# A change to a kernel

A Trainium2 kernel in raw Bass. Each change is traced through the code before it is run; then its result is given, and at the end why.

## The inputs

The reference program's inputs, by name, type and shape:

~~~text
L0_attn_hidden_states: float32 [2, 1024, 512]
L0_attn_Wq: float32 [4096, 512]
L0_attn_Wk: float32 [1024, 512]
L0_attn_Wv: float32 [1024, 512]
L0_attn_Wo: float32 [512, 4096]
L0_ffn_Wq: float32 [64, 512]
L0_ffn_Wr: float32 [48, 64]
L0_ffn_aux_keys: float32 [128, 64]
L0_ffn_aux_values: float32 [128, 512]
L0_ffn_Wvd: float32 [32, 512]
L0_ffn_Wvu: float32 [512, 32]
L0_ffn_Wu1: float32 [128, 512]
L0_ffn_bu1: float32 [128]
L0_ffn_Wu2: float32 [1, 128]
L0_ffn_bu2: float32 [1]
L0_ffn_gate_w1: float32 []
L0_ffn_gate_bias: float32 []
L0_ffn_log_rel: float32 [128]
L1_attn_Wq: float32 [512, 512]
L1_attn_Wk: float32 [512, 128]
L1_attn_Wv: float32 [512, 128]
L1_attn_Wo: float32 [512, 512]
L1_ffn_W: float32 [512, 512]
L1_ffn_bias: float32 [512]
L1_ffn_A: float32 [16, 16, 512]
L1_ffn_Bf: float32 [16, 512, 16]
L1_ffn_coeffs: float32 [16]
L1_ffn_scales: float32 [16]
~~~

## The kernel

This version passes the check below. Parts that the changes do not touch are left out, as marked.

~~~python
from contextlib import ExitStack
import numpy as np
import concourse.bass as bass
from concourse import mybir
F = mybir.dt.float32
R = mybir.dt.float32r
BF = mybir.dt.bfloat16
ALU = mybir.AluOpType
ACT = mybir.ActivationFunctionType
AX = mybir.AxisListType
P = 128
B, S, E = 2, 1024, 512
NT = S // P
EC = E // P
H0, KV0, D0 = 32, 8, 128
GQ = H0 // KV0
KV1, D1 = 8, 16
NSLOT, BOT, RDIM, VB, TOPK = 128, 64, 48, 32, 8
LN_EPS = 1e-5
# ... lines 20 to 23 left out
CQ = 2 * P
HALF = S // 2
# ... lines 26 to 35 left out
def build(nc, a, out):
    ctx = ExitStack()
    with ctx:
        def sbuf(stack, name, shape, dt=F):
            return stack.enter_context(nc.sbuf_tensor(name, shape, dt))
        def sem(name):
            return ctx.enter_context(nc.semaphore(name))
# ... lines 43 to 47 left out
        bu1_c = sbuf(ctx, "bu1_c", [P, 1])
        wu2_c = sbuf(ctx, "wu2_c", [P, 1])
        scal_b = sbuf(ctx, "scal_b", [P, 4])
# ... lines 51 to 53 left out
        router = sbuf(ctx, "router", [P, 2 * P])
        auxvu = sbuf(ctx, "auxvu", [P, E])
        mv0 = sbuf(ctx, "mv0", [P, B * NT, 2])
        rstd0 = sbuf(ctx, "rstd0", [P, B * NT])
        half_norm = sbuf(ctx, "half_norm", [P, B * NT])
        cs1 = sbuf(ctx, "cs1", [P, NT, 2 * D1])
        xts = ExitStack()
        with xts:
            xT_hi = sbuf(xts, "xT_hi", [P, EC, S], R)
            xT_lo = sbuf(xts, "xT_lo", [P, EC, S], R)
        xgs = ExitStack()
        with xgs:
            x_s = sbuf(xgs, "x_s", [P, NT - 1, E])
            g_s = sbuf(xgs, "g_s", [P, NT - 1, E])
        p1 = sbuf(ctx, "p1", [P, 3, GQ, 512])
        sumT = sbuf(ctx, "sumT", [P, 2, S])
        acc = sbuf(ctx, "acc", [P, NT, E])
# ... lines 71 to 73 left out
        psum = ctx.enter_context(nc.psum_tensor("psum", [P, 8, 512], F))
        g0_dram = nc.dram_tensor("g0_scratch", [B * S, E], F, kind="Internal").ap()
# ... lines 76 to 101 stand in the diff
            sinT = sbuf(phx, "sinT", [P, S])
            raw = sbuf(phx, "raw", [P, HALF])
            swp = sbuf(phx, "swp", [P, HALF])
            q_f = sbuf(phx, "q_f", [P, HALF])
            k_f = sbuf(phx, "k_f", [P, S])
            wq_hi = sbuf(phx, "wq_hi", [P, GQ, 512], R)
            wq_lo = sbuf(phx, "wq_lo", [P, GQ, 512], R)
# ... lines 109 to 114 stand in the diff
            qT_lo = sbuf(phx, "qT_lo", [P, GQ, S], R)
            pha = ExitStack()
            with pha:
# ... lines 118 to 120 left out
                queryT = sbuf(pha, "queryT", [P, S])
                zb = sbuf(pha, "zb", [P, S])
                zt = sbuf(pha, "zt", [P, S])
# ... lines 124 to 128 left out
                ex_a = sbuf(pha, "ex_a", [P, NT, E])
                above = sbuf(pha, "above", [P, 1520])
                xn = sbuf(pha, "xn", [P, NT, E])
            phb = ExitStack()
# ... lines 133 to 144 left out
        with phd:
            phc = ExitStack()
            with phc:
# ... lines 148 to 153 left out
                g_last = sbuf(phc, "g_last", [P, E])
            kT1 = sbuf(phd, "kT1", [P, 3, S], R)
            wo1 = sbuf(phd, "wo1", [P, EC, E])
            qTa = sbuf(phd, "qTa", [P, NP1, S], R)
            qTb = sbuf(phd, "qTb", [P, 2 * NP1, S], R)
            nm1 = sbuf(phd, "nm1", [P, 2, 2, 2, NT])
            nmn = sbuf(phd, "nmn", [P, 2, NT, 2])
            rc1 = sbuf(phd, "rc1", [P, 2 * GQ * S // P])
            junk = sbuf(phd, "junk", [P, 4, 512], BF)
            o_st = sbuf(phd, "o_st", [P, 2, 512])
            y_sb = sbuf(phd, "y_sb", [P, NY, E])
            gx = sbuf(phd, "gx", [P, NT, E])
            q1 = sbuf(phd, "q1", [P, NT, E])
            k1 = sbuf(phd, "k1", [P, NT, KV1 * D1])
            bias_b = sbuf(phd, "bias_b", [P, E])
# ... lines 169 to 171 left out
            ctxT = sbuf(phd, "ctxT", [P, EC, S])
            ra = sbuf(phd, "ra", [P, QK1])
            rb = sbuf(phd, "rb", [P, QK1])
# ... lines 175 to 181 stand in the diff
            "g0_ready", "g0_stored",
            "tabs_loaded", "w_loaded0", "w_loaded1", "w_hi_done", "w_ready", "prep_psum", "raw_ready", "swapped", "roped",
# ... lines 184 to 202 left out
        def hilo(pe, dst, lhs, rhs, start=True, stop=True):
# ... lines 204 to 265 left out
        def staged(n, kind):
            src = w_st[:, n % 2, :]
# ... lines 268 to 287 left out
        NKM, NQM = 3, 4
# ... lines 289 to 307 left out
        def ring_orders():
# ... lines 309 to 311 left out
            for g in range(NQ1):
                for c in range(CH):
                    gn, cn = ahead(g, c)
                    if gn < NQ1:
                        kr += [("S", gn, cn, j) for j in range(GQ)]
                    q = qm_turn(g, c)
                    if q:
                        qr += [("S", q[0], q[1], q[2] + j) for j in range(GQ)]
# ... lines 320 to 333 left out
        block = ctx.enter_context(nc.Block())
# ... lines 335 to 357 stand in the diff
                I0, L0 = NI * b, NL * b
# ... lines 359 to 371 left out
                for k in range(NY):
# ... lines 373 to 381 stand in the diff
                load_item(6)
                sp.wait_ge(s["g0_ready"], b + 1)
                g0b = g0_dram.rearrange("(b t p) e -> b p t e", b=B, p=P)[b, :, :, :]
                sp.dma_start(g0b, xn[:]).then_inc(s["g0_stored"], 16)
# ... lines 386 to 398 left out
                for h in range(2):
                    cs = slice(2 * h, 2 * h + 2)
# ... lines 401 to 406 left out
                sp.dma_start(bias_b[:], a["bias1"].partition_broadcast(P)[:, 0, :]).then_inc(s["bias_loaded"], 16)
# ... lines 408 to 413 left out
                for g in range(NQ1):
                    for half in range(2):
# ... lines 416 to 419 left out
                        cols = slice(512 * half, 512 * half + 512)
# ... lines 421 to 448 left out
            for k in range(NY):
                sp.wait_ge(s[f"y_stored{k}"], ONE + 4 * NT * B)
            sp.wait_ge(s["g0_stored"], 16 * B)
        @block.gpsimd
        def _(pool):
            give_credit(pool, "gpsimd")
            pool.memset(router[:], 0.0).then_inc(s["consts"], 1)
# ... lines 456 to 458 left out
            pool.memset(pr_ones[:], 1.0)
            pool.memset(ones[:], 1.0)
            pool.drain()
# ... lines 462 to 470 left out
            pool.affine_select(out=row64[:], in_=row64[:], compare_op=ALU.not_equal, fill=1.0, base=-BOT,
                               pattern=[[0, 1]], channel_multiplier=1)
# ... lines 473 to 480 stand in the diff
                    _, kind, _, j = ITEMS[n]
# ... lines 482 to 484 left out
                def rope(n):
                    _, kind, g, j, half = LUMPS[n]
                    cols = slice(HALF * half, HALF * half + HALF)
                    pool.wait_ge(s["raw_ready"], L0 + n + 1)
                    if kind == "k":
                        need(pool, "k_ready", 2 * (KV0 * b + g))
                        dst = k_f[:, cols]
                    else:
                        need(pool, "q_ready", Q0 + Q_ORDER[g, j, half])
                        dst = q_f[:]
                    pool.tensor_tensor(dst, raw[:], cosT[:, cols], ALU.mult).then_inc(s["cos_mul"], 1)
                    pool.wait_ge(s["swapped"], 32 * (L0 + n + 1))
                    pool.tensor_tensor(swp[:], swp[:], sinT[:, cols], ALU.mult).then_inc(s["rope_mul"], 1)
                    pool.wait_ge(s["rope_mul"], L0 + n + 1)
                    pool.tensor_tensor(dst, dst, swp[:], ALU.add).then_inc(s["roped"], 1)
                def q_rest(n):
                    _, _, g, j, half = LUMPS[n]
                    cols = slice(HALF * half, HALF * half + HALF)
# ... lines 503 to 510 stand in the diff
                        .then_inc(s["xn_ready"], 1)
                split_lo(0)
                pool.wait_ge(s["wa_hi_done"], b + 1)
# ... lines 514 to 519 stand in the diff
                rope(1)
                split_lo(4)
# ... lines 522 to 531 left out
                def residual(t):
                    pool.wait_ge(s["oproj_evac"], NU * (b + 1) - NT + t + 1)
                    pool.tensor_tensor(acc[:, t, :], acc[:, t, :], g_s[:, t, :], ALU.mult).then_inc(s["x1_mul"], 1)
                    pool.wait_ge(s["x1_mul"], (NT - 1) * b + t + 1)
                    pool.tensor_tensor(acc[:, t, :], acc[:, t, :], x_s[:, t, :], ALU.add).then_inc(s["x1_sum"], 1)
                def w1_split(n):
                    c, cols = n // 2, slice(W1_STEP * (n % 2), W1_STEP * (n % 2) + W1_STEP)
                    if n % 4 == 0:
                        pool.wait_ge(s[f"w1_loaded{n // 4}"], 32 * (b + 1))
                    pool.tensor_copy(w1_hi[:, c, cols], w1_f[:, c, cols]).then_inc(s["w1_hi_done"], 1)
# ... lines 542 to 544 left out
                def rstd1(lo, hi):
                    pool.wait_ge(s["x1_stats"], NT * b + hi)
                    pool.tensor_tensor(rs1[:, lo:hi], rs1[:, lo:hi], minus_half[:, 0:hi - lo], ALU.pow).then_inc(s["x1_rstd"], 1)
# ... lines 548 to 567 left out
                def k_stack(g, ts, done):
                    n = ts.stop - ts.start
                    src = k1[:].rearrange("p t (g d) -> p t g d", d=D1)[:, ts, g, :]
                    dst = k_st[:, g % 2, ts, :, :]
# ... lines 572 to 575 left out
                    pool.drain()
# ... lines 577 to 580 left out
                def q_parts(g, ts):
                    src = q1[:].rearrange("p t (g j d) -> p t g j d", j=GQ, d=D1)[:, ts, g, :, :]
                    return src, q_st[:, g % 2, ts, :, :]
                def q_stack_hi(g, ts):
                    src, dst = q_parts(g, ts)
# ... lines 586 to 588 left out
                def q_stack_lo(g, ts, done):
                    src, dst = q_parts(g, ts)
                    pool.drain()
# ... lines 592 to 594 left out
                def mask_diagonal(g, c):
                    pool.wait_ge(s["km_exp"], NKR * b + K_RING["S", g, c, GQ - 1] + 1)
# ... lines 597 to 600 left out
                def max_rows(g, p):
# ... lines 602 to 604 left out
                    pool.drain()
                    pool.tensor_scalar(nmn[:, p, :, :], m, -1.0, None, ALU.mult)
                    pool.drain()
                    pool.tensor_copy(heads[:, :, :, MX], nmn[:, p, :, :])
                    pool.drain()
                    pool.tensor_tensor(heads[:, :, :, MX + 1], nmn[:, p, :, :], heads[:, :, :, MX].bitcast(F), ALU.subtract)\
                        .then_inc(s["nm_ready"], 1)
                def normalize(n):
                    pool.wait_ge(s["recip_spread"], 16 * 2 * GQ * (NPR * b + n + 1))
                    for half in range(2):
                        cols = slice(512 * half, 512 * half + 512)
# ... lines 616 to 651 left out
        @block.tensor
        def _(pe):
# ... lines 654 to 677 stand in the diff
                    pe.wait_ge(s["xn_ready"], base + t + 1)
                    pe.wait_ge(s["xT_lo_done"], ONE + base + max(t - 1, 0))
                    for c in range(EC):
                        last = pe.matmul(bank(t % 2)[:, c * P:(c + 1) * P], src[:, t, c * P:(c + 1) * P], ident[:],
# ... lines 682 to 686 left out
                M, O, TA, TB = 7, 6, 4, 5
# ... lines 688 to 691 left out
                def lump(n):
# ... lines 693 to 696 left out
                    for c in range(EC):
                        last = hilo(pe, bank(M), (w[0][:, c * P:(c + 1) * P], w[1][:, c * P:(c + 1) * P]),
                                    xT(c, HALF * half, HALF * half + HALF), c == 0, c == EC - 1)
                    last.then_inc(s["prep_psum"], 1)
                    m_user[0] = (s["raw_ready"], L0 + n + 1)
                for t in range(NT):
# ... lines 703 to 708 stand in the diff
                    for c in range(EC):
                        last = hilo(pe, bank(4 + h), (wa_hi[:, c, P:2 * P], wa_lo[:, c, P:2 * P]),
# ... lines 711 to 714 left out
                pe.wait_ge(s["query_done"], 2 * (b + 1))
                for t in range(NT):
# ... lines 717 to 722 stand in the diff
                                    xT(c, 512 * h, 512 * h + 512), c == 0, c == EC - 1)
# ... lines 724 to 726 left out
                for t in range(NT):
                    last = pe.matmul(psum[:, 2 + t // 4, (t % 4) * P:(t % 4 + 1) * P], sc[:, t, :], ident[:],
# ... lines 729 to 734 stand in the diff
                lump(3)
                pe.wait_ge(s["eT_done"], b + 1)
                def aux(t):
                    if t >= 4:
                        pe.wait_ge(s["g0_lin"], ONE + NT * b + t - 3)
                    pe.matmul(bank(2 + t % 4), eT[:, t, :], auxvu[:], start=True, stop=True).then_inc(s["aux_psum"], 1)
# ... lines 741 to 746 left out
                def scores(t):
# ... lines 748 to 755 left out
                    for bi, part in enumerate((slots[0:4], slots[4:])):
# ... lines 757 to 760 left out
                        dst = psum[:, 2 * (t % 2) + bi, 0:n * P]
# ... lines 762 to 852 left out
                def stack_T(x):
# ... lines 854 to 868 left out
                    for i in range(4):
                        t = 4 * half + i
                        src = k_st[:, g % 2, t, :, :] if what == "K" else q_st[:, g % 2, t, 2 * p:2 * p + 2, :]
# ... lines 872 to 893 left out
                def pv1(g, c):
                    i, q0, w = k_chunks()[c]
                    half = q0 // 512
                    if c in DIAG:
                        pe.wait_ge(s["p_masked"], len(DIAG) * (NQ1 * b + g) + DIAG.index(c) + 1)
                    else:
                        pe.wait_ge(s["km_exp"], K0 + K_RING["S", g, c, GQ - 1] + 1)
                    if i == 0:
                        pe.wait_ge(s["pv1_evac"], ONE + P0 + 2 * g + half)
                    at = q0 - 512 * half
                    for j in range(GQ):
                        last = pe.matmul(psum[VS * j:VS * (j + 1), Y1, at:at + w], v_st[:, i, g, :], p1[:, c % 3, j, 0:w],
                                         start=(i == 0), stop=(i == 4 * half + 3))
                    if i == 4 * half + 3:
                        last.then_inc(s["pv1_psum"], 1)
# ... lines 909 to 946 left out
                for g in range(NQ1):
                    for c in range(CH):
# ... lines 949 to 957 left out
                        for j in range(GQ):
                            if nxt[0] < NQ1:
# ... lines 960 to 968 stand in the diff
                    for t in range(YT, NT):
                        y_part(t, c)
        @block.scalar
        def _(act):
# ... lines 973 to 984 stand in the diff
                def hi_of(t, base):
                    act.wait_ge(s["xT_psum"], base + t + 1)
                    act.activation(xT_hi[:, :, t * P:(t + 1) * P], psum[:, t % 2, :].rearrange("p (c n) -> p c n", c=EC),
                                   ACT.Copy).then_inc(s["xT_hi_done"], 1)
                I0, L0, Q0, N0, C0, U0 = NI * b, NL * b, NQ * b, NS * b, NC * b, NU * b
                M, O, TA, TB = 7, 6, 4, 5
                def w_hi(n):
# ... lines 992 to 1003 left out
                    act.activation(w_slot(kind, j)[0], staged(n, kind), ACT.Copy).then_inc(s["w_hi_done"], 1)
                def raw_copy(n):
# ... lines 1006 to 1008 left out
                    act.activation(raw[:], psum[:, M, :], ACT.Copy).then_inc(s["raw_ready"], 1)
                def q_hi(n):
# ... lines 1011 to 1013 left out
                    act.activation(qT_hi[:, j, HALF * half:HALF * half + HALF], q_f[:], ACT.Copy).then_inc(s["q_hi_done"], 1)
                def k_hi(g, copy):
                    act.wait_ge(s["roped"], L0 + LUMP_OF["k", g, 0, 1] + 1)
                    need(act, "scores_ready", N0 + TG * g)
# ... lines 1018 to 1025 stand in the diff
                    if t == 1:
                        act.wait_ge(s["y_ready"], ONE + NT * b)
                        w_hi(0)
                    if t == 3:
                        act.wait_ge(s["wa_loaded"], 16 * (b + 1))
                        act.activation(wa_hi[:], wa_f[:], ACT.Copy).then_inc(s["wa_hi_done"], 1)
                    if t in (5, 6):
                        w_hi(t - 4)
# ... lines 1034 to 1039 stand in the diff
                                          psum[:, bk, :].rearrange("p (t k n) -> p t k n", t=2, k=2)[:, :, 0, :], ACT.Copy)
                last.then_inc(s["sc_done"], 1)
                w_hi(4)
                for h in range(2):
                    cols = slice(512 * h, 512 * h + 512)
                    act.wait_ge(s["z_psum"], 2 * b + h + 1)
# ... lines 1046 to 1051 stand in the diff
                for t in range(NT):
                    last = act.activation(sc[:, t, :], rep[:, t, :], ACT.Exp, bias=sma[:, 6, t:t + 1])
# ... lines 1054 to 1057 left out
                act.activation(eT[:].rearrange("p t n -> p (t n)"),
                               psum[:, 2:4, :].rearrange("p a n -> p (a n)"), ACT.Copy).then_inc(s["eT_done"], 1)
# ... lines 1060 to 1064 left out
                for t in range(NT):
                    act.wait_ge(s["g0_lin"], ONE + NT * b + t + 1)
                    act.activation(ex_a[:, t, :], xn[:, t, :], ACT.Tanh, scale=0.5).then_inc(s["g0_exp"], 1)
# ... lines 1068 to 1074 left out
                def exp(t):
                    act.wait_ge(s["negmax_ready"], N0 + t + 1)
                    need(act, "t_full", 2 * (N0 + t - 2))
                    act.activation(probs[:, t % 3, :], psum[:, 2 * (t % 2):2 * (t % 2) + 2, :]
                                   .rearrange("p a n -> p (a n)")[:, 0:KEYS], ACT.Exp, bias=stat[:, 0, t % 4:t % 4 + 1],
                                   accum_out=stat[:, 1, t % 4:t % 4 + 1]).then_inc(s["exp_done"], 1)
# ... lines 1081 to 1091 left out
                def o_hi(c):
                    act.wait_ge(s["pv_done"], C0 + c + 1)
                    need(act, "oproj_psum", U0 + c // 2)
                    cols = slice(CQ * (c % 2), CQ * (c % 2) + CQ)
                    act.activation(oT_hi[:, cols], psum[:, O, cols], ACT.Copy).then_inc(s["o_hi_done"], 1)
# ... lines 1097 to 1143 left out
                def stack_evac(x):
                    what, g, p, half = x
                    cols = slice(512 * half, 512 * half + 512)
                    dst = {"K": kT1[:, g % 3, cols], "T1": qTa[:, p, cols], "T2": qTb[:, 2 * (g % 2) + p, cols]}[what]
                    n = K_RING[x]
                    act.wait_ge(s["km_psum"], K0 + n + 1)
                    act.activation(dst, psum[:, KM + n % NKM, :], ACT.Copy).then_inc(s["km_exp"], 1)
# ... lines 1151 to 1155 left out
                def out_evac(g, half):
                    act.wait_ge(s["pv1_psum"], P0 + 2 * g + half + 1)
                    act.wait_ge(s[f"o_moved{half}"], moved(b, g))
                    act.activation(o_st[:, half, :], psum[:, Y1, :], ACT.Copy).then_inc(s["pv1_evac"], 1)
# ... lines 1160 to 1177 left out
        def _(dve):
            give_credit(dve, "vector")
# ... lines 1180 to 1224 stand in the diff
                    dve.tensor_tensor(xT_lo[:, :, t * P:(t + 1) * P], psum[:, t % 2, :].rearrange("p (c n) -> p c n", c=EC),
                                      xT_hi[:, :, t * P:(t + 1) * P].bitcast(F), ALU.subtract).then_inc(s["xT_lo_done"], 1)
                I0, L0, Q0, N0, C0, U0 = NI * b, NL * b, NQ * b, NS * b, NC * b, NU * b
                M, O, TA, TB = 7, 6, 4, 5
                def k_lo(g, copy):
                    n = 2 * (KV0 * b + g) + copy
                    dve.wait_ge(s["k_hi_done"], n + 1)
# ... lines 1232 to 1257 stand in the diff
                dve.drain()
                for t in range(NT):
                    dve.match_replace(rep[:, t, :], top8[:, t, :], sc[:, t, :], -3.0e38)
                dve.drain()
                dve.tensor_tensor(rep[:], rep[:], sc[:], ALU.is_equal)
                dve.drain()
                for i, bk in enumerate((0, 1, 4, 5)):
                    dve.scalar_tensor_tensor(rep[:, 2 * i:2 * i + 2, :], rep[:, 2 * i:2 * i + 2, :], NEG,
                                             psum[:, bk, :].rearrange("p (t k n) -> p t k n", t=2, k=2)[:, :, 1, :],
                                             ALU.mult, ALU.add)
                dve.drain()
                dve.tensor_reduce(mx, rep[:], AX.X, ALU.max, negate=True).then_inc(s["att_in"], 1)
                dve.wait_ge(s["z_ready"], 2 * (b + 1))
                dve.tensor_scalar(zt[:], zt[:], GELU_A, 1.0, ALU.mult, ALU.add)
                dve.drain()
                dve.tensor_tensor(zt[:], zt[:], zb[:], ALU.mult).then_inc(s["gelu_in"], 1)
                dve.wait_ge(s["att_exp"], b + 1)
                dve.tensor_reduce(ssum, sc[:], AX.X, ALU.add)
                dve.wait_ge(s["gelu_exp"], b + 1)
                dve.scalar_tensor_tensor(zt[:], zt[:], 1.0, zb[:], ALU.add, ALU.mult).then_inc(s["gelu_out"], 1)
                k_lo(0, 0)
                dve.wait_ge(s["learned_psum"], b + 1)
                dve.tensor_scalar(sig, psum[:, O, 0:NT], 0.5, scal_b[:, 0:1], ALU.mult, ALU.add).then_inc(s["gate_in"], 1)
                dve.drain()
# ... lines 1282 to 1285 left out
                dve.drain()
                dve.tensor_tensor(u, u, hn, ALU.add)
                dve.drain()
                dve.tensor_scalar(u, u, 0.0, 5.0, ALU.max, ALU.min)
                dve.drain()
                dve.tensor_scalar(u, u, 0.5, 1.0 / 1.5, ALU.subtract, ALU.mult)
                dve.drain()
                dve.tensor_scalar(u, u, 0.0, 1.0, ALU.max, ALU.min)
                dve.drain()
                dve.tensor_scalar(u, u, scal_b[:, 1:2], scal_b[:, 2:3], ALU.mult, ALU.add).then_inc(s["gate_in"], 1)
                dve.wait_ge(s["gate_exp"], 2 * b + 2)
                dve.tensor_scalar(gate, u, 0.5, 0.5, ALU.mult, ALU.add)
                dve.drain()
                dve.tensor_scalar(tmp, gate, 0.05, None, ALU.is_ge)
                dve.drain()
                dve.tensor_tensor(gate, gate, tmp, ALU.mult)
                dve.drain()
                dve.tensor_tensor(coef, coef, gate, ALU.mult)
                dve.drain()
# ... lines 1305 to 1309 left out
                for t in range(NT):
                    dve.wait_ge(s["aux_psum"], NT * b + t + 1)
                    dve.scalar_tensor_tensor(xn[:, t, :], psum[:, 2 + t % 4, :], coef[:, t:t + 1], xn[:, t, :],
                                             ALU.mult, ALU.add).then_inc(s["g0_lin"], 1)
# ... lines 1314 to 1317 left out
                dve.drain()
                def negmax(t):
# ... lines 1320 to 1323 left out
                    dve.tensor_tensor(sl, sl, m, ALU.add).then_inc(s["masked"], 1)
# ... lines 1325 to 1328 left out
                def recip(t):
                    dve.wait_ge(s["exp_done"], N0 + t + 1)
                    dve.reciprocal(stat[:, 2, t % 4:t % 4 + 1], stat[:, 1, t % 4:t % 4 + 1]).then_inc(s["recip_ready"], 1)
                def t_lo(t):
                    for k in range(2):
                        n = 4 - k
                        dve.wait_ge(s["t_hi_done"], 2 * (N0 + t) + k + 1)
                        dst = (slice(None), (t // 2) % 2, slice(4 * k, 4 * k + n), slice((t % 2) * P, (t % 2 + 1) * P))
                        dve.tensor_tensor(pT_lo[dst], psum[:, TA + k, 0:n * P].rearrange("p (k n) -> p k n", k=n),
                                          pT_hi[dst].bitcast(F), ALU.subtract).then_inc(s["t_evac"], 1)
                def o_lo(c):
                    dve.wait_ge(s["o_hi_done"], C0 + c + 1)
                    cols = slice(CQ * (c % 2), CQ * (c % 2) + CQ)
                    dve.tensor_tensor(oT_lo[:, cols], psum[:, O, cols], oT_hi[:, cols].bitcast(F), ALU.subtract)\
                        .then_inc(s["o_lo_done"], 1)
                def v_lo_of(p):
                    for f in range(V_FILLS):
                        dve.wait_ge(s["v_hi_done"], V_FILLS * (KV0 // 2 * b + p) + f + 1)
                        sl = (slice(None), slice(2 * f, 2 * f + 2), slice(None))
                        dve.scalar_tensor_tensor(v_lo[sl], psum[:, M if f % 2 == 0 else O, :].rearrange("p (k n) -> p k n", k=2), 0.5,
                                          v_hi[sl].bitcast(F), ALU.mult, ALU.subtract).then_inc(s["v_evac"], 1)
# ... lines 1350 to 1356 left out
                def stats1(t):
                    dve.bn_stats(st1[:, t, :], acc[:, t, :])
                    dve.drain()
                    dve.bn_aggr(mv1[:, t, :], st1[:, t, :])
                    dve.drain()
                    dve.tensor_scalar(rs1[:, t:t + 1], mv1[:, t, 1:2], LN_EPS, None, ALU.add).then_inc(s["x1_stats"], 1)
                def xn1(t):
                    if t in (0, 4, 6, 7):
                        dve.wait_ge(s["x1_rstd"], 4 * b + (0, 4, 6, 7).index(t) + 1)
                    dve.tensor_scalar(gx[:, t, :], acc[:, t, :], mv1[:, t, 0:1], rs1[:, t:t + 1],
                                      ALU.subtract, ALU.mult).then_inc(s["xn_ready"], 1)
# ... lines 1368 to 1391 left out
                dve.drain()
# ... lines 1393 to 1397 left out
                dve.drain()
                dve.wait_ge(s["xx_loaded"], 32 * (b + 1))
                dve.tensor_tensor(end, end, x_last[:], ALU.add)
                dve.drain()
                stats1(NT - 1)
                def qkv_out(u):
# ... lines 1404 to 1415 left out
                    dve.drain()
                    dve.tensor_tensor(q1[:, u, :], ra[:, 0:E], rb[:, 0:E], ALU.add)
                    dve.tensor_tensor(k1[:, u, :], ra[:, E:QK1], rb[:, E:QK1], ALU.add).then_inc(s["qkv_evac"], 1)
# ... lines 1419 to 1421 left out
                    dve.tensor_tensor(g_lin[:, u % 2, :], psum[:, 6 + u % 2, :], bias_b[:], ALU.add).then_inc(s["ffn_lin"], 1)
                def silu(u):
                    dve.wait_ge(s["ffn_exp"], NT * b + u + 1)
                    dve.scalar_tensor_tensor(gx[:, u, :], g_exp[:, u % 2, :], 1.0, g_lin[:, u % 2, :],
                                             ALU.add, ALU.mult).then_inc(s["ffn_done"], 1)
# ... lines 1427 to 1435 left out
                dve.drain()
# ... lines 1437 to 1442 left out
                def maximum(g, p, e):
# ... lines 1444 to 1448 left out
                    src, dst = psum[:, QM + n % NQM, 0:w], nm1[:, p, h, k0 // 512, i:i + 1]
# ... lines 1450 to 1455 left out
                def max_rows(g, p):
                    dve.wait_ge(s["qm_max"], Q1 + Q_RING["S", g, p, 2 * CH - 1] + 1)
                    dve.tensor_tensor(nm1[:, p, :, 0, 4:NT], nm1[:, p, :, 0, 4:NT], nm1[:, p, :, 1, 4:NT], ALU.max)\
                        .then_inc(s["nm_max"], 1)
                def sum_recip(n):
                    dve.wait_ge(s["sums_in"], 16 * (NPR * b + n + 1))
                    dve.reciprocal(rc1[:], rc1[:]).then_inc(s["recip1"], 1)
                def divide_half(n, half):
                    cols = slice(512 * half, 512 * half + 512)
# ... lines 1465 to 1467 left out
                    dve.drain()
# ... lines 1469 to 1490 left out
                for t in range(NT):
# ... lines 1492 to 1498 left out
                    dve.drain()
                    dve.tensor_tensor(y_sb[:, t % NY, :], y_sb[:, t % NY, :], acc[:, t, :], ALU.add).then_inc(s["y_ready"], 1)
def tables():
# ... lines 1502 to 1510 left out
    cs1 = np.concatenate([np.cos(f1), np.cos(f1), -np.sin(f1), np.sin(f1)], 1) * r1
    cs1 = cs1.reshape(NT, P, 2 * D1).transpose(1, 0, 2)
# ... lines 1513 to 1519 left out
def layouts(i):
# ... lines 1521 to 1523 left out
    scal = np.zeros((1, 4), np.float32)
    scal[0, 0], scal[0, 1], scal[0, 2] = i["L0_ffn_bu2"][0], i["L0_ffn_gate_w1"], i["L0_ffn_gate_bias"]
# ... lines 1526 to 1560 left out
~~~

## The check

Each version is built for the chip and then run in the instruction-level simulator with its race detector on. The run must end, and the outputs must be finite and agree with the reference within bounds. A version can fail by a data race, a semaphore race, a deadlock, NaN or inf, wrong values, a read of memory that it has not written, or a refusal by the build. The simulator fills memory that was never written with NaN and refuses most reads of bytes that still belong to an earlier tile.

## Change 1, to the kernel above

~~~diff
--- before.py
+++ after.py
@@ -76,26 +76,6 @@
         sums_dram = nc.dram_tensor("sums_scratch", [B, KV1 // 2, 2 * GQ, S], F, kind="Internal").ap()
         recip_dram = nc.dram_tensor("recip_scratch", [B, KV1 // 2, 2 * GQ, S], F, kind="Internal").ap()
         weff_dram = nc.dram_tensor("weff_scratch", [P, EC * E], F, kind="Internal").ap()
-        pre = ExitStack()
-        with pre:
-            pr_keysT = sbuf(pre, "pr_keysT", [P, P])
-            pr_wr = sbuf(pre, "pr_wr", [P, P])
-            pr_wrT = sbuf(pre, "pr_wrT", [P, P])
-            pr_rkT = sbuf(pre, "pr_rkT", [P, P])
-            pr_avT = sbuf(pre, "pr_avT", [P, EC, P])
-            pr_wvdT = sbuf(pre, "pr_wvdT", [P, EC, P])
-            pr_wvuT = sbuf(pre, "pr_wvuT", [P, E])
-            pr_avd = sbuf(pre, "pr_avd", [P, P])
-            pr_a = sbuf(pre, "pr_a", [P, 2, E])
-            pr_b = sbuf(pre, "pr_b", [P, 2, E])
-            pr_w = sbuf(pre, "pr_w", [P, EC, E])
-            pr_cs = sbuf(pre, "pr_cs", [P, 2, 2])
-            pr_mix = sbuf(pre, "pr_mix", [P, 2])
-            pr_x = sbuf(pre, "pr_x", [P, B * NT, E])
-            pr_st = sbuf(pre, "pr_st", [P, B * NT, 6])
-            pr_sm = sbuf(pre, "pr_sm", [P, 8 * B * NT])
-            pr_mh = sbuf(pre, "pr_mh", [P, B * NT])
-            pr_ones = sbuf(pre, "pr_ones", [P, P])
         phx = ExitStack()
         with phx:
             cosT = sbuf(phx, "cosT", [P, S])
@@ -109,6 +89,26 @@
             wkv_hi = sbuf(phx, "wkv_hi", [P, EC, 2 * D0], R)
             wkv_lo = sbuf(phx, "wkv_lo", [P, EC, 2 * D0], R)
             w_st = sbuf(phx, "w_st", [P, 2, 512])
+            pre = ExitStack()
+            with pre:
+                pr_keysT = sbuf(pre, "pr_keysT", [P, P])
+                pr_wr = sbuf(pre, "pr_wr", [P, P])
+                pr_wrT = sbuf(pre, "pr_wrT", [P, P])
+                pr_rkT = sbuf(pre, "pr_rkT", [P, P])
+                pr_avT = sbuf(pre, "pr_avT", [P, EC, P])
+                pr_wvdT = sbuf(pre, "pr_wvdT", [P, EC, P])
+                pr_wvuT = sbuf(pre, "pr_wvuT", [P, E])
+                pr_avd = sbuf(pre, "pr_avd", [P, P])
+                pr_a = sbuf(pre, "pr_a", [P, 2, E])
+                pr_b = sbuf(pre, "pr_b", [P, 2, E])
+                pr_w = sbuf(pre, "pr_w", [P, EC, E])
+                pr_cs = sbuf(pre, "pr_cs", [P, 2, 2])
+                pr_mix = sbuf(pre, "pr_mix", [P, 2])
+                pr_x = sbuf(pre, "pr_x", [P, NT, E])
+                pr_st = sbuf(pre, "pr_st", [P, B * NT, 6])
+                pr_sm = sbuf(pre, "pr_sm", [P, 8 * B * NT])
+                pr_mh = sbuf(pre, "pr_mh", [P, B * NT])
+                pr_ones = sbuf(pre, "pr_ones", [P, P])
             kT_hi = sbuf(phx, "kT_hi", [P, 2, KEYS], R)
             kT_lo = sbuf(phx, "kT_lo", [P, 2, KEYS], R)
             qT_hi = sbuf(phx, "qT_hi", [P, GQ, S], R)
@@ -175,7 +175,7 @@
             g_lin = sbuf(phd, "g_lin", [P, 2, E])
             g_exp = sbuf(phd, "g_exp", [P, 2, E])
         s = {n: sem(n) for n in (
-            "consts", "pro_loaded", "pro_x", "pro_mm", "pro_evac", "pro_act", "pro_stats", "pro_pow", "pro_weff",
+            "consts", "pro_loaded", "pro_x", "pro_var", "pro_mm", "pro_evac", "pro_act", "pro_stats", "pro_pow", "pro_weff",
             "x_loaded", "wa_loaded", "wa_hi_done", "wa_lo_done", "xn_ready", "xT_psum", "xT_hi_done", "xT_lo_done",
             "z_psum", "z_ready", "gelu_in", "gelu_out", "learned_psum", "gelu_exp", "query_psum", "query_done", "router_psum", "sc_done", "gate_in",
             "gate_exp", "att_in", "att_exp", "eT_psum", "eT_done", "aux_psum", "g0_lin", "g0_exp",
@@ -335,23 +335,23 @@
         @block.sync
         def _(sp):
             give_credit(sp, "sync")
-            x_view = a["x"].rearrange("(t p) e -> p t e", p=P)
-            sp.dma_start(pr_x[:], x_view).then_inc(s["pro_x"], 16)
-            pro = [(pr_keysT[:], a["keysT"]), (pr_wr[:], a["wr"]), (pr_wrT[:], a["wrT"]),
-                   (pr_avT[:], a["avT"]), (pr_wvdT[:], a["wvdT"]), (pr_wvuT[:], a["wvuT"]),
-                   (pr_a[:], a["lora_a"]), (pr_b[:], a["lora_b"]), (pr_w[:], a["w_ffn1"]), (pr_cs[:], a["mix"]),
-                   (cs1[:], a["cs1"]),
-                   (bu1_c[:], a["bu1"]), (wu2_c[:], a["wu2"]),
-                   (scal_b[:], a["scal"].partition_broadcast(P)[:, 0, :])]
-            for dst, src in pro:
-                sp.dma_start(dst, src).then_inc(s["pro_loaded"], 16)
-            sp.wait_ge(s["consts"], 1)
-            sp.dma_start(router[BOT:BOT + 1, 0:P], a["log_rel"]).then_inc(s["pro_loaded"], 16)
-            sp.dma_start(router[BOT:BOT + 1, P:2 * P], a["log_rel"]).then_inc(s["pro_loaded"], 16)
-            sp.wait_ge(s["pro_evac"], 4 + EC)
-            sp.dma_start(weff_dram, pr_w[:].rearrange("p c e -> p (c e)")).then_inc(s["pro_weff"], 16)
-            sp.wait_ge(s["pro_weff"], 16)
-            sp.wait_ge(s["pro_stats"], 5)
+            x0 = a["x3"][0, :, :].rearrange("(t p) e -> p t e", p=P)
+            for k in range(2):
+                sp.dma_start(xn[:, 4 * k:4 * k + 4, :], x0[:, 4 * k:4 * k + 4, :]).then_inc(s["pro_x"], 16)
+            def prologue_loads():
+                pro = [(pr_keysT[:], a["keysT"]), (pr_wr[:], a["wr"]), (pr_wrT[:], a["wrT"]),
+                       (pr_avT[:], a["avT"]), (pr_wvdT[:], a["wvdT"]), (pr_wvuT[:], a["wvuT"]),
+                       (pr_cs[:], a["mix"]),
+                       (pr_a[:], a["lora_a"]), (pr_b[:], a["lora_b"]), (pr_w[:], a["w_ffn1"]),
+                       (cs1[:], a["cs1"]),
+                       (bu1_c[:], a["bu1"]), (wu2_c[:], a["wu2"]),
+                       (scal_b[:], a["scal"].partition_broadcast(P)[:, 0, :])]
+                for dst, src in pro:
+                    sp.dma_start(dst, src).then_inc(s["pro_loaded"], 16)
+                sp.wait_ge(s["consts"], 1)
+                sp.dma_start(router[BOT:BOT + 1, 0:P], a["log_rel"]).then_inc(s["pro_loaded"], 16)
+                sp.dma_start(router[BOT:BOT + 1, P:2 * P], a["log_rel"]).then_inc(s["pro_loaded"], 16)
+                sp.dma_start(pr_x[:], a["x3"][1, :, :].rearrange("(t p) e -> p t e", p=P)).then_inc(s["pro_x"], 16)
             for b in range(B):
                 xb = a["x3"][b, :, :].rearrange("(t p) e -> p t e", p=P)
                 w_src = {"q": a["wq"], "k": a["wk"], "v": a["wv"], "o": a["wo"]}
@@ -373,9 +373,14 @@
                     sp.wait_ge(s[f"y_stored{k}"], ONE + 4 * NT * b)
                 sp.dma_start(cosT[:], a["cosT"]).then_inc(s["tabs_loaded"], 16)
                 sp.dma_start(sinT[:], a["sinT"]).then_inc(s["tabs_loaded"], 16)
+                if b == 0:
+                    prologue_loads()
                 load_item(2)
                 load_item(3)
                 load_item(4)
+                if b == 0:
+                    sp.wait_ge(s["pro_evac"], 4 + EC)
+                    sp.dma_start(weff_dram, pr_w[:].rearrange("p c e -> p (c e)")).then_inc(s["pro_weff"], 16)
                 for n in range(PRE_LUMPS):
                     swap(n)
                 load_item(5)
@@ -473,8 +478,11 @@
             pool.drain()
             pool.memset(pr_mh[:], -0.5).then_inc(s["consts"], 1)
             pool.wait_ge(s["consts"], 2)
-            pool.wait_ge(s["pro_stats"], 1)
-            pool.tensor_tensor(rstd0[:], pr_sm[:, 0:B * NT], pr_mh[:], ALU.pow).then_inc(s["pro_pow"], 1)
+            def rstd_of(n):
+                pool.wait_ge(s["pro_var"], n + 1)
+                cols = slice(NT * n, NT * n + NT)
+                pool.tensor_tensor(rstd0[:, cols], pr_sm[:, cols], pr_mh[:, cols], ALU.pow).then_inc(s["pro_pow"], 1)
+            rstd_of(0)
             for b in range(B):
                 I0, L0, Q0 = NI * b, NL * b, NQ * b
                 def split_lo(n):
@@ -503,8 +511,9 @@
                     pool.wait_ge(s["q_hi_done"], Q0 + Q_ORDER[g, j, half] + 1)
                     pool.tensor_tensor(qT_lo[:, j, cols], q_f[:], qT_hi[:, j, cols].bitcast(F), ALU.subtract)\
                         .then_inc(s["q_ready"], 1)
-                pool.wait_ge(s["pro_pow"], 1)
-                pool.wait_ge(s["x_loaded"], 16 * (b + 1))
+                if b > 0:
+                    pool.wait_ge(s["pro_pow"], 2)
+                    pool.wait_ge(s["x_loaded"], 16 * b)
                 for t in range(NT if b > 0 else 0):
                     n = NT * b + t
                     pool.tensor_scalar(xn[:, t, :], xn[:, t, :], mv0[:, n, 0:1], rstd0[:, n:n + 1], ALU.subtract, ALU.mult)\
@@ -514,6 +523,8 @@
                 pool.tensor_tensor(wa_lo[:], wa_f[:], wa_hi[:].bitcast(F), ALU.subtract).then_inc(s["wa_lo_done"], 1)
                 split_lo(1)
                 split_lo(2)
+                if b == 0:
+                    rstd_of(1)
                 pool.wait_ge(s["tabs_loaded"], 32 * (b + 1))
                 rope(0)
                 split_lo(3)
@@ -654,24 +665,22 @@
             give_credit(pe, "tensor")
             bank = lambda i: psum[:, i, :]
             pe.wait_ge(s["consts"], 2)
-            pe.wait_ge(s["pro_loaded"], 16 * 16)
-            pe.matmul(bank(0)[:, 0:P], pr_wrT[:], pr_keysT[:], start=True, stop=True).then_inc(s["pro_mm"], 1)
-            for c in range(EC):
-                last = pe.matmul(bank(1)[:, 0:P], pr_wvdT[:, c, :], pr_avT[:, c, :], start=(c == 0), stop=(c == EC - 1))
-            last.then_inc(s["pro_mm"], 1)
-            pe.wait_ge(s["pro_evac"], 2)
-            pe.matmul(bank(2)[:, 0:P], pr_wr[:], pr_rkT[:], start=True, stop=True).then_inc(s["pro_mm"], 1)
-            pe.matmul(bank(3), pr_avd[:], pr_wvuT[:], start=True, stop=True).then_inc(s["pro_mm"], 1)
-            pe.wait_ge(s["pro_act"], 1)
-            for c in range(EC):
-                for k in range(2):
-                    last = pe.matmul(bank(4 + c), pr_a[:, k, c * P:(c + 1) * P], pr_b[:, k, :],
-                                     start=(k == 0), stop=(k == 1))
+            def prologue():
+                pe.wait_ge(s["pro_loaded"], 16 * 16)
+                pe.matmul(bank(0)[:, 0:P], pr_wrT[:], pr_keysT[:], start=True, stop=True).then_inc(s["pro_mm"], 1)
+                for c in range(EC):
+                    last = pe.matmul(bank(1)[:, 0:P], pr_wvdT[:, c, :], pr_avT[:, c, :], start=(c == 0), stop=(c == EC - 1))
                 last.then_inc(s["pro_mm"], 1)
-            pe.wait_ge(s["pro_act"], 3)
-            pe.wait_ge(s["pro_evac"], 4)
-            pe.matmul(bank(2)[:, 0:2], pr_ones[:], pr_sm[:, 6 * B * NT:6 * B * NT + 2], start=True, stop=True)\
-                .then_inc(s["pro_mm"], 1)
+                pe.wait_ge(s["pro_evac"], 2)
+                pe.matmul(bank(2)[:, 0:P], pr_wr[:], pr_rkT[:], start=True, stop=True).then_inc(s["pro_mm"], 1)
+                pe.matmul(bank(3), pr_avd[:], pr_wvuT[:], start=True, stop=True).then_inc(s["pro_mm"], 1)
+                pe.wait_ge(s["pro_stats"], 2)
+                for c in range(EC):
+                    for k in range(2):
+                        last = pe.matmul(bank(4 + c), pr_a[:, k, c * P:(c + 1) * P], pr_b[:, k, :],
+                                         start=(k == 0), stop=(k == 1))
+                    last.then_inc(s["pro_mm"], 1)
+                pe.wait_ge(s["pro_evac"], 4 + EC)
             for b in range(B):
                 need(pe, "km_exp", NKR * b)
                 def transposed(t, src, base):
@@ -703,6 +712,8 @@
                     transposed(t, xn, 2 * NT * b)
                 pe.wait_ge(s["xT_lo_done"], ONE + 2 * NT * b + NT)
                 pe.wait_ge(s["y_ready"], ONE + NT * b)
+                if b == 0:
+                    prologue()
                 lump(0)
                 pe.wait_ge(s["wa_lo_done"], b + 1)
                 for h in range(2):
@@ -717,6 +728,10 @@
                     last = pe.matmul(psum[:, rbank[t // 2], (t % 2) * 256:(t % 2) * 256 + 256], queryT[:, t * P:(t + 1) * P],
                                      router[:], start=True, stop=True)
                 last.then_inc(s["router_psum"], 1)
+                if b == 0:
+                    pe.wait_ge(s["pro_act"], 1)
+                    pe.matmul(bank(O)[:, 0:2], pr_ones[:], pr_sm[:, 6 * B * NT:6 * B * NT + 2], start=True, stop=True)\
+                        .then_inc(s["pro_mm"], 1)
                 for h in range(2):
                     for c in range(EC):
                         last = hilo(pe, bank(2 + h), (wa_hi[:, c, 0:P], wa_lo[:, c, 0:P]),
@@ -729,6 +744,7 @@
                                      start=True, stop=True, is_transpose=True)
                 last.then_inc(s["eT_psum"], 1)
                 pe.wait_ge(s["gelu_out"], b + 1)
+                pe.wait_ge(s["pro_stats"], 4)
                 for t in range(NT):
                     last = pe.matmul(psum[:, O, t:t + 1], zt[:, t * P:(t + 1) * P], wu2_c[:], start=True, stop=True)
                 last.then_inc(s["learned_psum"], 1)
@@ -960,9 +976,10 @@
                                 k_scores(*nxt, j)
                             if q:
                                 q_scores(q[0], q[1], q[2] + j)
+                            if j == 1:
+                                pv1(g, c)
                         if x_turn(g, c):
                             stack_T(x_turn(g, c))
-                        pv1(g, c)
                         if (g, c) in Y_AT:
                             y_part(*Y_AT[g, c])
                 for c in range(EC):
@@ -973,12 +990,6 @@
             give_credit(act, "scalar")
             act.wait_ge(s["consts"], 2)
             act.activation(ident_r[:], ident[:], ACT.Copy)
-            act.wait_ge(s["pro_stats"], 3)
-            act.activation(pr_sm[:, 7 * B * NT:7 * B * NT + 1], pr_sm[:, 0:1], ACT.Copy).then_inc(s["pro_act"], 1)
-            act.activation(pr_sm[:, 7 * B * NT + 1:7 * B * NT + 2], pr_sm[:, 0:1], ACT.Copy).then_inc(s["pro_act"], 1)
-            act.wait_ge(s["pro_stats"], 4)
-            act.activation(half_norm[:], pr_sm[:, B * NT:2 * B * NT], ACT.Ln, bias=1.0,
-                           accum_out=pr_sm[:, 6 * B * NT:6 * B * NT + 1]).then_inc(s["pro_act"], 1)
             def load_x(n):
                 act.dma_start(xn[:], a["x3"][n, :, :].rearrange("(t p) e -> p t e", p=P)).then_inc(s["x_loaded"], 16)
             for b in range(B):
@@ -1018,8 +1029,6 @@
                     act.activation(kT_hi[:, copy, :], k_f[:, P:S] if copy == 0 else k_f[:, 0:KEYS], ACT.Copy)\
                         .then_inc(s["k_hi_done"], 1)
                 act.wait_ge(s["ctx_ready"], ONE + NQ1 * b)
-                if b == 0:
-                    load_x(0)
                 act.dma_start(wa_f[:], a["wa"]).then_inc(s["wa_loaded"], 16)
                 for t in range(NT):
                     hi_of(t, 2 * NT * b)
@@ -1034,6 +1043,10 @@
                 raw_copy(0)
                 w_hi(3)
                 raw_copy(1)
+                if b == 0:
+                    act.wait_ge(s["pro_stats"], 3)
+                    act.activation(half_norm[:], pr_sm[:, B * NT:2 * B * NT], ACT.Ln, bias=1.0,
+                                   accum_out=pr_sm[:, 6 * B * NT:6 * B * NT + 1]).then_inc(s["pro_act"], 1)
                 act.wait_ge(s["router_psum"], b + 1)
                 for i, bk in enumerate((0, 1, 4, 5)):
                     last = act.activation(sc[:, 2 * i:2 * i + 2, :],
@@ -1046,6 +1059,9 @@
                     act.activation(zb[:, cols], psum[:, 2 + h, :], ACT.Identity, bias=bu1_c[:, 0:1])
                     act.activation(zt[:, cols], psum[:, 2 + h, :], ACT.Square, bias=bu1_c[:, 0:1]).then_inc(s["z_ready"], 1)
                 raw_copy(2)
+                if b == 0:
+                    act.wait_ge(s["pro_weff"], 16)
+                    act.wait_ge(s["pro_stats"], 4)
                 k_hi(0, 0)
                 k_hi(0, 1)
                 act.wait_ge(s["att_in"], b + 1)
@@ -1180,45 +1196,52 @@
             N2 = B * NT
             def sm(i, n=N2):
                 return pr_sm[:, i * N2:i * N2 + n]
-            dve.wait_ge(s["pro_x"], 16)
-            for t in range(N2):
-                dve.bn_stats(pr_st[:, t, :], pr_x[:, t, :])
-            dve.drain()
-            for t in range(N2):
-                dve.bn_aggr(mv0[:, t, :], pr_st[:, t, :])
-            dve.drain()
-            dve.tensor_scalar(sm(0), mv0[:, :, 1], LN_EPS, None, ALU.add).then_inc(s["pro_stats"], 1)
-            dve.memset(sm(6, 2), 0.0)
-            dve.wait_ge(s["pro_loaded"], 16 * 16)
-            dve.tensor_tensor(pr_mix[:], pr_cs[:, :, 0], pr_cs[:, :, 1], ALU.mult)
-            dve.drain()
-            for k in range(2):
-                last = dve.tensor_scalar(pr_b[:, k, :], pr_b[:, k, :], pr_mix[:, k:k + 1], None, ALU.mult)
-                last.then_inc(s["pro_stats"], 1)
-            dve.wait_ge(s["pro_pow"], 1)
-            dve.tensor_tensor(sm(2), rstd0[:], rstd0[:], ALU.mult)
-            dve.drain()
-            dve.tensor_tensor(sm(1), sm(2), mv0[:, :, 1], ALU.mult).then_inc(s["pro_stats"], 1)
-            dve.wait_ge(s["pro_mm"], 1)
-            dve.tensor_copy(pr_rkT[:], psum[:, 0, 0:P]).then_inc(s["pro_evac"], 1)
-            dve.wait_ge(s["pro_mm"], 2)
-            dve.tensor_copy(pr_avd[:], psum[:, 1, 0:P]).then_inc(s["pro_evac"], 1)
-            dve.wait_ge(s["pro_mm"], 3)
-            dve.tensor_scalar(router[0:BOT, 0:P], psum[0:BOT, 2, 0:P], float(RDIM) ** -0.5, None, ALU.mult)
-            dve.tensor_scalar(router[0:BOT, P:2 * P], pr_keysT[0:BOT, :], float(BOT) ** -0.5, None, ALU.mult)\
-                .then_inc(s["pro_evac"], 1)
-            dve.wait_ge(s["pro_mm"], 4)
-            dve.tensor_copy(auxvu[:], psum[:, 3, :]).then_inc(s["pro_evac"], 1)
-            for c in range(EC):
-                dve.wait_ge(s["pro_mm"], 5 + c)
-                dve.tensor_tensor(pr_w[:, c, :], psum[:, 4 + c, :], pr_w[:, c, :], ALU.add).then_inc(s["pro_evac"], 1)
-            dve.wait_ge(s["pro_mm"], 5 + EC)
-            dve.tensor_scalar(sm(3, 1), psum[:, 2, 0:1], 1.0 / (B * S), 1e-6, ALU.mult, ALU.add)
-            dve.drain()
-            dve.reciprocal(sm(4, 1), sm(3, 1))
-            dve.drain()
-            dve.tensor_scalar(half_norm[:], half_norm[:], sm(4, 1), 0.5, ALU.mult, ALU.mult).then_inc(s["pro_stats"], 1)
-            dve.drain()
+            def variances(n):
+                for t in range(NT):
+                    if n == 0 and t % 4 == 0:
+                        dve.wait_ge(s["pro_x"], 16 * (t // 4 + 1))
+                    dve.bn_stats(pr_st[:, NT * n + t, :], xn[:, t, :] if n == 0 else pr_x[:, t, :])
+                dve.drain()
+                for t in range(NT):
+                    dve.bn_aggr(mv0[:, NT * n + t, :], pr_st[:, NT * n + t, :])
+                dve.drain()
+                cols = slice(NT * n, NT * n + NT)
+                dve.tensor_scalar(pr_sm[:, cols], mv0[:, cols, 1], LN_EPS, None, ALU.add).then_inc(s["pro_var"], 1)
+            def prologue():
+                dve.memset(sm(6, 2), 0.0)
+                dve.wait_ge(s["pro_loaded"], 16 * 16)
+                dve.tensor_tensor(pr_mix[:], pr_cs[:, :, 0], pr_cs[:, :, 1], ALU.mult)
+                dve.drain()
+                for k in range(2):
+                    dve.tensor_scalar(pr_b[:, k, :], pr_b[:, k, :], pr_mix[:, k:k + 1], None, ALU.mult).then_inc(s["pro_stats"], 1)
+                dve.wait_ge(s["pro_mm"], 1)
+                dve.tensor_copy(pr_rkT[:], psum[:, 0, 0:P]).then_inc(s["pro_evac"], 1)
+                dve.wait_ge(s["pro_mm"], 2)
+                dve.tensor_copy(pr_avd[:], psum[:, 1, 0:P]).then_inc(s["pro_evac"], 1)
+                dve.wait_ge(s["pro_mm"], 3)
+                dve.tensor_scalar(router[0:BOT, 0:P], psum[0:BOT, 2, 0:P], float(RDIM) ** -0.5, None, ALU.mult)
+                dve.tensor_scalar(router[0:BOT, P:2 * P], pr_keysT[0:BOT, :], float(BOT) ** -0.5, None, ALU.mult)\
+                    .then_inc(s["pro_evac"], 1)
+                dve.wait_ge(s["pro_mm"], 4)
+                dve.tensor_copy(auxvu[:], psum[:, 3, :]).then_inc(s["pro_evac"], 1)
+                for c in range(EC):
+                    dve.wait_ge(s["pro_mm"], 5 + c)
+                    dve.tensor_tensor(pr_w[:, c, :], psum[:, 4 + c, :], pr_w[:, c, :], ALU.add).then_inc(s["pro_evac"], 1)
+                dve.wait_ge(s["pro_x"], 48)
+                variances(1)
+                dve.wait_ge(s["pro_pow"], 2)
+                dve.tensor_tensor(sm(2), rstd0[:], rstd0[:], ALU.mult)
+                dve.drain()
+                dve.tensor_tensor(sm(1), sm(2), mv0[:, :, 1], ALU.mult).then_inc(s["pro_stats"], 1)
+            def mean_variance():
+                dve.wait_ge(s["pro_mm"], 5 + EC)
+                dve.tensor_scalar(sm(3, 1), psum[:, 6, 0:1], 1.0 / (B * S), 1e-6, ALU.mult, ALU.add)
+                dve.drain()
+                dve.reciprocal(sm(4, 1), sm(3, 1))
+                dve.drain()
+                dve.tensor_scalar(half_norm[:], half_norm[:], sm(4, 1), 0.5, ALU.mult, ALU.mult).then_inc(s["pro_stats"], 1)
+                dve.drain()
+            variances(0)
             for b in range(B):
                 def lo_of(t, base):
                     dve.wait_ge(s["xT_hi_done"], base + t + 1)
@@ -1232,26 +1255,28 @@
                     dve.tensor_tensor(kT_lo[:, copy, :], k_f[:, P:S] if copy == 0 else k_f[:, 0:KEYS],
                                       kT_hi[:, copy, :].bitcast(F), ALU.subtract).then_inc(s["k_ready"], 1)
                 hn = sma[:, 10, :]
-                dve.tensor_copy(hn, half_norm[:].rearrange("p (b t) -> p b t", b=B)[:, b, :])
                 if b == 0:
                     dve.wait_ge(s["pro_pow"], 1)
-                    dve.wait_ge(s["x_loaded"], 16)
                 for t in range(NT):
                     if b == 0:
                         dve.tensor_scalar(xn[:, t, :], xn[:, t, :], mv0[:, t, 0:1], rstd0[:, t:t + 1], ALU.subtract, ALU.mult)\
                             .then_inc(s["xn_ready"], 1)
                     if b > 0:
-                        lo_of(t, 0 + 2 * NT * b)
+                        lo_of(t, 2 * NT * b)
                     elif t > 0:
                         lo_of(t - 1, 0)
                 if b == 0:
                     lo_of(NT - 1, 0)
+                    prologue()
                 sig, u, gate, ssum, coef, mx = sma[:, 1, :], sma[:, 2, :], sma[:, 3, :], sma[:, 4, :], sma[:, 5, :], sma[:, 6, :]
                 tmp = sma[:, 7, :]
                 for h in range(2):
                     dve.wait_ge(s["query_psum"], 2 * b + h + 1)
                     dve.tensor_scalar(queryT[:, 512 * h:512 * h + 512], psum[:, 4 + h, :], row64[:], None, ALU.add)\
                         .then_inc(s["query_done"], 1)
+                if b == 0:
+                    mean_variance()
+                dve.tensor_copy(hn, half_norm[:].rearrange("p (b t) -> p b t", b=B)[:, b, :])
                 dve.wait_ge(s["sc_done"], b + 1)
                 for t in range(NT):
                     dve.max(top8[:, t, :], sc[:, t, :])
~~~

### Trace

1. The diff in order.
   - SBUF: `pre` moves inside `phx`, after `w_st`, and its space is then reused by `kT_hi`, `kT_lo`, `qT_hi`, `qT_lo`. `pr_x` shrinks to `[P, NT, E]`.
   - Semaphores: `pro_var` is new.
   - SP: `x0` goes into `xn` as two DMAs on `pro_x`. `prologue_loads()` runs later and ends with a third `pro_x` DMA. The `weff_dram` store follows `load_item(4)`.
   - Pool: `rstd_of(0)` and `rstd_of(1)`; the `x_loaded` wait becomes `16 * b` for b > 0.
   - PE: `prologue()` before `lump(0)`, banks 0 to 7; the norm sum moves to bank 6; a `pro_stats` wait precedes `learned_psum`; `pv1` moves to j == 1.
   - ACT: `Ln` after `raw_copy(1)`; `load_x(0)` goes; two waits precede `k_hi(0, 0)`.
   - DVE: `variances`, `prologue`, `mean_variance`; the `hn` copy moves later.

2. Space of `pre`, per partition. Four square tiles take 2048, three of 2048 bring 8192, `pr_avd` 8704, `pr_a` and `pr_b` 16896, `pr_w` 25088, `pr_cs` and `pr_mix` 25112, `pr_x` 41496, the last four 42968. The printed `k_f[:, P:S]` makes KEYS 896, so the two kT tiles take 14336 and the two qT tiles 32768, 47104 together. Apart from small padding, `pre` ends inside `qT_lo`. It does not reach `xn` in `pha`, which now receives x early.

3. Does a kT or qT write land on a live `pre` tile? The first writer is ACT `k_hi(0, 0)`, behind `pro_weff` 16 and `pro_stats` 4. The weff store was issued after `pro_evac` 8, so every prologue matmul has been evacuated, and its read of `pr_w` has ended. `pro_stats` counts 2 from the `pr_b` scaling, 3 from `sm(1)`, 4 from `half_norm`; 4 follows `variances(1)`, the `pro_pow` 2 wait covering Pool's read of `pr_mh`, and `pro_mm` 9 covering `pr_ones`. `kT_lo` follows `k_hi_done`, `qT_lo` follows `q_hi_done`. The position of the `q_hi` calls on ACT is left out; those printed around the waits show none ahead of them. No overlap is found in the printed lines.

4. `pro_loaded`: the list has 14 entries (six matrices, `pr_cs`, `pr_a`, `pr_b`, `pr_w`, `cs1`, `bu1_c`, `wu2_c`, `scal_b`), and the two router rows make 16. PE and DVE wait `16 * 16`, the whole total, so no partial mix of these DMAs can meet the wait.

5. `pro_x`. The writers on SP are
   `for k in range(2): sp.dma_start(xn[:, 4 * k:4 * k + 4, :], ...).then_inc(s["pro_x"], 16)`
   with no wait between them, and later the `pr_x` load, also 16. The reader is
   `if n == 0 and t % 4 == 0: dve.wait_ge(s["pro_x"], 16 * (t // 4 + 1))`.
   At t = 0 the wait is 16, at t = 4 it is 32, and before `variances(1)` it is 48.

6. Can the value 16 be reached without the first DMA being complete? Both DMAs are issued back to back on one queue and both raise the same semaphore. The Trainium skill's DMA page says that a DMA's engines finish independently and each post +1, that completion is not FIFO per issuing engine, and that with two DMAs in flight on one semaphore a wait for the first count can pass before the first has fully landed. So 9 increments from k = 0 and 7 from k = 1 give 16, or k = 1 alone does. `bn_stats` on `xn[:, 0, :]` would then read bytes still being written.

7. Does anything else order the two? Between the issues there is only the loop, and DVE has no second wait before `bn_stats` at t = 0. The wait at t = 4 comes after those reads. Nothing on SP waits on `pro_x` either. The suspicion stands: wait 16 is satisfiable by different increments on every run.

8. The third DMA can mix into the wait of 32 as well. Before it, SP performs the y credit waits and `consts` 1, none of which is tied to `variances(0)`. Its increments can therefore arrive while DVE waits for 32. The wait of 48 is the full total and closes.

9. Printed code elsewhere separates in-flight loads: `w_loaded0`/`w_loaded1`, `w1_loaded{n // 4}`, `o_moved{half}`, `y_stored{k}`; and `tabs_loaded` waits for 32, both DMAs. `pro_x` is the one place printed with a wait on an intermediate total of unordered DMAs.

10. PSUM. `prologue()` on PE starts after `xT_lo_done` reaches NT, so banks 0 and 1 are free. Its last wait, `pro_evac` 8, precedes `lump(0)` in bank 7. Bank 6 takes the norm sum once `pro_act` is 1; DVE reads it in `mean_variance`, and PE waits `pro_stats` 4 before the learned matmuls overwrite bank 6. These close.

11. Deadlock. Pool `rstd_of(1)` needs `pro_var` 2, from DVE after its eight evacuations, which need PE's prologue, which needs loads that SP issues before `load_item(2)`. Pool's `split_lo(2)` needs `w_hi(2)` at ACT's t == 6, ahead of any prologue wait. ACT waits `pro_stats` 3 after `raw_copy(1)`; DVE reaches 3 via `pro_pow` 2, which Pool gives before `rope(0)`. PE waits `pro_act` 1 after the router matmuls, so `lump(1)` must precede them; that call is in left-out lines. DVE's `query_done` precedes `mean_variance`, so the router matmuls can run. No printed cycle.

12. Counts and order. With `load_x(0)` gone, b = 1 expects `x_loaded` 16, which agrees with one load. `pro_pow` is 1 at `rstd_of(0)`, then 2; DVE at b = 0 waits 1 and reads `rstd0[:, 0:8]`. The `hn` copy follows `mean_variance`, with a drain between. `half_norm` is written by ACT before `pro_act` 1, then by DVE after `pro_mm` 9, which PE issues only after `pro_act` 1.

13. `pv1(g, c)` at j == 1 still waits its own `km_exp` or `p_masked` count for scores asked for by an earlier step, and `pv1_evac` when i == 0. ACT's interleaving is left out; the printed waits show no read ahead of its producer.

14. Ranking: the wait of 16 on `pro_x` is present on every schedule and is the first thing DVE meets. With several increments able to satisfy it, the likely report is a semaphore race. A data race on `xn` is the same fault under another name, and the unseen `lump(1)` position is a lesser risk. The forecast is failure by a semaphore race.

Verdict before the run: it fails with a semaphore race (chance of passing: 10 in 100).

### Result

The version failed with a semaphore race.

~~~text
SemaphoreRace: DVE (I-40361) waits for semaphore $102 pro_x >= 16, which can be met by SP (I-58) (incremented it to 16) and also by SP (I-59) (incremented it to 32): on hardware the wait may pass after either.
~~~

## Trying a fix

Steps 5 to 8 found this. In the message, DVE I-40361 is the wait for `pro_x` >= 16 at t == 0, I-58 is the k = 0 load and I-59 the k = 1 load. Each of the three loads, `pr_x` included, needs its own semaphore.

~~~diff
--- before.py
+++ after.py
@@ -176,5 +176,5 @@
             g_exp = sbuf(phd, "g_exp", [P, 2, E])
         s = {n: sem(n) for n in (
-            "consts", "pro_loaded", "pro_x", "pro_var", "pro_mm", "pro_evac", "pro_act", "pro_stats", "pro_pow", "pro_weff",
+            "consts", "pro_loaded", "pro_x", "pro_x0", "pro_x1", "pro_var", "pro_mm", "pro_evac", "pro_act", "pro_stats", "pro_pow", "pro_weff",
             "x_loaded", "wa_loaded", "wa_hi_done", "wa_lo_done", "xn_ready", "xT_psum", "xT_hi_done", "xT_lo_done",
             "z_psum", "z_ready", "gelu_in", "gelu_out", "learned_psum", "gelu_exp", "query_psum", "query_done", "router_psum", "sc_done", "gate_in",
@@ -338,5 +338,5 @@
             x0 = a["x3"][0, :, :].rearrange("(t p) e -> p t e", p=P)
             for k in range(2):
-                sp.dma_start(xn[:, 4 * k:4 * k + 4, :], x0[:, 4 * k:4 * k + 4, :]).then_inc(s["pro_x"], 16)
+                sp.dma_start(xn[:, 4 * k:4 * k + 4, :], x0[:, 4 * k:4 * k + 4, :]).then_inc(s[f"pro_x{k}"], 16)
             def prologue_loads():
                 pro = [(pr_keysT[:], a["keysT"]), (pr_wr[:], a["wr"]), (pr_wrT[:], a["wrT"]),
@@ -1200,5 +1200,5 @@
                 for t in range(NT):
                     if n == 0 and t % 4 == 0:
-                        dve.wait_ge(s["pro_x"], 16 * (t // 4 + 1))
+                        dve.wait_ge(s[f"pro_x{t // 4}"], 16)
                     dve.bn_stats(pr_st[:, NT * n + t, :], xn[:, t, :] if n == 0 else pr_x[:, t, :])
                 dve.drain()
@@ -1228,5 +1228,5 @@
                     dve.wait_ge(s["pro_mm"], 5 + c)
                     dve.tensor_tensor(pr_w[:, c, :], psum[:, 4 + c, :], pr_w[:, c, :], ALU.add).then_inc(s["pro_evac"], 1)
-                dve.wait_ge(s["pro_x"], 48)
+                dve.wait_ge(s["pro_x"], 16)
                 variances(1)
                 dve.wait_ge(s["pro_pow"], 2)
~~~

Each wait for 16 now has one DMA that can meet it: `pro_x0` and `pro_x1` guard the halves of `xn`, and `pro_x` guards only `pr_x`. No data or order moves. Two more semaphores are taken, and the total is not printed. The first fault stopped the run early, so a slip in the moved prologue, the reuse of `pre` or the earlier `pv1` could still show, but the trace found none in the printed lines. Chance of passing: 80 in 100.

The patched version passed the check.

The pass confirms that each of the three waits is now met by its own load alone, and that the moved prologue, the reuse of `pre`'s space and the earlier `pv1` hide no second fault that this check finds; the patched version was not run on a chip. The patch cures the fault. Both halves still load back to back, with no wait added and no part of the change given up. The unprinted semaphore total did not stop the build. No other printed place needs the same mending.

## Why change 1 failed

The Trainium skill's DMA page gives the rule: each engine of a DMA posts its own +1, so a second DMA in flight on the same semaphore can fill the count before the first has fully landed. Before the change, one `pro_x` load was issued and its whole 16 awaited.

A run on the chip could go wrong: the page records stale partitions read in this situation on trn2, and `bn_stats` could take statistics of `xn` bytes not yet loaded.

The trace in hindsight. The forecast of the verdict was right. Steps 5 to 7 decided it.

Steps 6 and 7 hold. Step 8's mixing of the third DMA into the wait of 32 is not named by the message, and it rests partly on the left-out lines 359 to 371, which SP runs before that load; the patched version splits that load off too, so its pass does not test this step.

Step 2 sets "small padding" aside, and steps 3, 11 and 13 rest partly on left-out lines (`q_hi` calls, `lump(1)`, ACT's interleaving). The patched version keeps all of those and passes, so their doubts about the check are settled.

To carry over. When a change puts several DMAs in flight on one semaphore, as by splitting a load, check every wait for less than their total: each increment that the wait does not count must be ordered after the wait, or after the increments that it counts.
